# Output stage: more biased sums parked on chip, some residual adds moved from GpSimd to VectorE, and the waits between engines that follow from both

A Trainium2 kernel in raw Bass, reviewed for correctness before it was run.

## The reference

~~~python
import numpy as np
import jax
import jax.numpy as jnp
def _softmax(x, axis=-1):
    return jax.nn.softmax(x, axis=axis)
def _gelu(x):
    return jax.nn.gelu(x, approximate=True)
def _silu(x):
    return jax.nn.silu(x)
def _sigmoid(x):
    return jax.nn.sigmoid(x)
def _layernorm(x, axis=-1, eps=1e-05):
    m = jnp.mean(x, axis=axis, keepdims=True)
    v = jnp.var(x, axis=axis, keepdims=True)
    return (x - m) / jnp.sqrt(v + eps)
def _scatter_add(tgt, idx, src, axis=0):
    return tgt.at[idx].add(src)
def _segment_sum(src, seg, n):
    return jax.ops.segment_sum(src, seg, n)
kernel_name = 'mk_recurrent_d1_jaxref_r4_e008f3'
def setup_inputs(seed: int=0):
    np.random.seed(seed)
    _w = jnp.asarray
    def _L0_attn_setup():
        import jax, jax.numpy as jnp
        import numpy as np
        D_MODEL = 256
        N_STATE = 256
        def _ssm_scan(A, B_x):
            a = jnp.broadcast_to(A, B_x.shape)
            def combine(c1, c2):
                a1, b1 = c1
                a2, b2 = c2
                return (a1 * a2, a2 * b1 + b2)
            _, h = jax.lax.associative_scan(combine, (a, B_x), axis=1)
            return h
        key = jax.random.key(seed)
        k_x, k_A, k_Bw, k_Bb, k_Cw, k_Cb = jax.random.split(key, 6)
        x = jax.random.normal(k_x, (8, 512, D_MODEL), dtype=jnp.float32)
        log_A = jax.random.normal(k_A, (N_STATE,), dtype=jnp.float32) * 0.1 - 1.0
        bnd_B = 1.0 / np.sqrt(D_MODEL)
        B_w = jax.random.uniform(k_Bw, (N_STATE, D_MODEL), minval=-bnd_B, maxval=bnd_B, dtype=jnp.float32)
        B_b = jax.random.uniform(k_Bb, (N_STATE,), minval=-bnd_B, maxval=bnd_B, dtype=jnp.float32)
        bnd_C = 1.0 / np.sqrt(N_STATE)
        C_w = jax.random.uniform(k_Cw, (D_MODEL, N_STATE), minval=-bnd_C, maxval=bnd_C, dtype=jnp.float32)
        C_b = jax.random.uniform(k_Cb, (D_MODEL,), minval=-bnd_C, maxval=bnd_C, dtype=jnp.float32)
        return {'x': x, 'log_A': log_A, 'B_w': B_w, 'B_b': B_b, 'C_w': C_w, 'C_b': C_b}
    _L0_attn_in = _L0_attn_setup()
    def _L0_ffn_setup():
        import jax, jax.numpy as jnp
        import numpy as np
        B, S, H, I, E, TOP_K = (1, 512, 256, 512, 8, 2)
        key = jax.random.key(seed)
        ks = jax.random.split(key, 6)
        x = jax.random.normal(ks[0], (B, S, H), dtype=jnp.float32)
        Wr = jax.random.normal(ks[1], (H, E), dtype=jnp.float32) * (1.0 / np.sqrt(H))
        br = jnp.zeros((E,), dtype=jnp.float32)
        W1 = jax.random.normal(ks[2], (E, H, I), dtype=jnp.float32) * (1.0 / np.sqrt(H))
        W3 = jax.random.normal(ks[3], (E, H, I), dtype=jnp.float32) * (1.0 / np.sqrt(H))
        W2 = jax.random.normal(ks[4], (E, I, H), dtype=jnp.float32) * (1.0 / np.sqrt(I))
        return {'x': x, 'Wr': Wr, 'br': br, 'W1': W1, 'W3': W3, 'W2': W2}
    _L0_ffn_in = _L0_ffn_setup()
    _d = {'L0_attn_x': _L0_attn_in['x'], 'L0_attn_log_A': _L0_attn_in['log_A'], 'L0_attn_B_w': _L0_attn_in['B_w'], 'L0_attn_B_b': _L0_attn_in['B_b'], 'L0_attn_C_w': _L0_attn_in['C_w'], 'L0_attn_C_b': _L0_attn_in['C_b'], 'L0_ffn_Wr': _L0_ffn_in['Wr'], 'L0_ffn_br': _L0_ffn_in['br'], 'L0_ffn_W1': _L0_ffn_in['W1'], 'L0_ffn_W3': _L0_ffn_in['W3'], 'L0_ffn_W2': _L0_ffn_in['W2']}
    _x0 = _d['L0_attn_x']
    _d['L0_attn_x'] = jax.random.normal(jax.random.fold_in(jax.random.key(seed), 1), (8, 1024, 256), dtype=_x0.dtype)
    del _x0
    return _d
def reference(L0_attn_x, L0_attn_log_A, L0_attn_B_w, L0_attn_B_b, L0_attn_C_w, L0_attn_C_b, L0_ffn_Wr, L0_ffn_br, L0_ffn_W1, L0_ffn_W3, L0_ffn_W2):
    def _L0_attn_ref(x, log_A, B_w, B_b, C_w, C_b):
        import jax, jax.numpy as jnp
        import numpy as np
        D_MODEL = 256
        N_STATE = 256
        def _ssm_scan(A, B_x):
            a = jnp.broadcast_to(A, B_x.shape)
            def combine(c1, c2):
                a1, b1 = c1
                a2, b2 = c2
                return (a1 * a2, a2 * b1 + b2)
            _, h = jax.lax.associative_scan(combine, (a, B_x), axis=1)
            return h
        A = jax.nn.sigmoid(log_A)
        B_x = jnp.einsum('btd,nd->btn', x, B_w) + B_b
        h = _ssm_scan(A, B_x)
        y = jnp.einsum('btn,dn->btd', h, C_w) + C_b
        return y
    def _L0_ffn_ref(x, Wr, br, W1, W3, W2):
        import jax, jax.numpy as jnp
        import numpy as np
        B, S, H, I, E, TOP_K = (1, 512, 256, 512, 8, 2)
        logits = jnp.einsum('bsh,he->bse', x, Wr) + br
        routing_weights, expert_indices = jax.lax.top_k(logits, TOP_K)
        routing_weights = jax.nn.softmax(routing_weights, axis=-1)
        c = jnp.sum(jax.nn.one_hot(expert_indices, E, dtype=x.dtype) * routing_weights[..., None], axis=-2)
        gate = jnp.einsum('bsh,ehi->besi', x, W1)
        up = jnp.einsum('bsh,ehi->besi', x, W3)
        h = jax.nn.silu(gate) * up
        y = jnp.einsum('besi,eih->besh', h, W2)
        out = jnp.einsum('bse,besh->bsh', c, y)
        return out
    x = L0_attn_x
    xn = _layernorm(x, axis=-1)
    s = _L0_attn_ref(xn, L0_attn_log_A, L0_attn_B_w, L0_attn_B_b, L0_attn_C_w, L0_attn_C_b)
    g = _silu(_L0_ffn_ref(xn, L0_ffn_Wr, L0_ffn_br, L0_ffn_W1, L0_ffn_W3, L0_ffn_W2))
    x = x + s * g
    return x
_drawn_inputs = setup_inputs
def setup_inputs(seed=0):
    import zlib
    import numpy as np
    out = dict(_drawn_inputs(seed))
    spreads = {'L0_ffn_br': (0.0, 0.293)}
    factors = {'L0_attn_log_A': 64.0, 'L0_attn_B_b': 8.0, 'L0_attn_C_b': 6.491}
    for name, (base, spread) in spreads.items():
        noise = np.random.default_rng([zlib.crc32(name.encode()), seed]).standard_normal(out[name].shape)
        drawn = base * np.exp(spread * noise) if base else spread * noise
        out[name] = jnp.asarray(drawn.astype(out[name].dtype))
    for name, factor in factors.items():
        out[name] = (out[name] * factor).astype(out[name].dtype)
    return out
~~~

## The kernel before

This version passed the check below.

Parts that the change does not touch are left out, as marked.

~~~python
from contextlib import ExitStack, contextmanager
import concourse.bass as bass
from concourse import mybir
P = 128
BATCH, SEQ, D = 8, 1024, 256
E, I = 8, 512
N_STATE = 256
EPS = 1e-5
T = BATCH * SEQ
TILES = T // P
CT = 4
CHUNKS = TILES // CT
CW = CT * P
KD = D // P
ROW = D + 2
KI = I // P
KN = N_STATE // P
TW = 2 * P
PAIR_TILES = 2 * T // TW
ODD_TILES = E - 1
SLOT_TILES = 2 * PAIR_TILES + ODD_TILES + 1
GROUP = 8
assert PAIR_TILES == GROUP * (ODD_TILES + 1)
SWITCH_AT, COLUMN_AT, PAIR_EXPERT_AT, ODD_EXPERT_AT, SWITCHES_AT, PLAN = 0, PAIR_TILES, 136, 145, 153, 154
LOADED_AGAIN = range(4, 16)
PAIRS = 2 * TILES
W_COLS = 2 * KD * I + KI * D
W3_AT, W2_AT = KD * I, 2 * KD * I
W_PARTS = ((0, KD * I), (W3_AT, KD * I), (W2_AT, KI * D))
LO_AT = W2_AT
LN_GROUPS = ((0, 1), (1, 2)) + tuple((c, c + 2) for c in range(2, CHUNKS, 2))
LN_GROUP = [n for n, (a, b) in enumerate(LN_GROUPS) for c in range(a, b)]
SECOND_USE, FIRST_USE = CHUNKS - 2, 4
LOADS_FIRST = 8
DVE_TILES = [(0,) if c % 2 == 0 else () for c in range(CHUNKS - 2)] + [(0, 1), (0, 1, 2)]
POOL_TILES = [(1,) if c % 2 == 0 else (0, 1) for c in range(CHUNKS - 2)] + [(), (3,)]
ACT_TILES = [(2, 3)] * (CHUNKS - 1) + [()]
DVE_DONE, POOL_DONE, ACT_DONE = ([sum(1 for t in of[:c + 1] if t) for c in range(CHUNKS)] for of in (DVE_TILES, POOL_TILES, ACT_TILES))
Q = 32
LOWEST = -3.0e38
XG_RING, Y_RING, OH_RING = 4, 2, 3
LAST_PARTS = ((0, 2 * D, 5), (2 * D, D, 7), (3 * D, D, 0))
S_BANKS = ((0, 1), (2, 3), (4, 6), (5, 7))
HALVES = 2 * (CHUNKS - 1)
PARKED = 3
PLACED = 9
LAST_PREPARED = 24
ZERO_PARTS = 4
BX_ORDER = (0, 1, 2, 3, 6, 4, 5, *range(7, CHUNKS))
BX_EARLY, BX_BEFORE, BX_AFTER = 5, 10, 14
BX_BESIDE = (0, 1, 3, 5, 6, 7, 9, 11)
BX_KEPT_AT = (3, 4, 5, 7, 8, 9, 11, 13)
EARLY_BANKS = (5, 7)
BATCH_TILES = 4
BATCHES = TILES // BATCH_TILES
@contextmanager
def loop(eng, start, end, step):
    with eng.Fori(0, (end - start) // step) as n:
        yield n * step + start
def build(nc, x, log_A, B_w, B_b, C_w, C_b, Wr, br, W1, W3, W2, out):
    f32, f32r, bf16, i32 = mybir.dt.float32, mybir.dt.float32r, mybir.dt.bfloat16, mybir.dt.int32
    ALU, ACT, AX = mybir.AluOpType, mybir.ActivationFunctionType, mybir.AxisListType
    x_v = x.rearrange("b (j p) d -> p (b j) d", p=P)
    out_v = out.rearrange("b (j p) d -> p (b j) d", p=P)
    xn_rows = nc.dram_tensor("xn_rows", [T + TW, ROW], f32).ap()
    xn_v = xn_rows[0:T, 0:D].rearrange("(j p) d -> p j d", p=P)
    weights_v = xn_rows[0:T, D:ROW].rearrange("(j p) k -> p j k", p=P)
    y_rows = nc.dram_tensor("y_rows", [T + TW, D], f32).ap()
    y_v = y_rows[0:T, :].rearrange("(j p) d -> p j d", p=P)
    ctx = ExitStack()
    with ctx:
        def sb(name, shape, dt, where=ctx):
            return where.enter_context(nc.sbuf_tensor(name, shape, dt))
        def sem(name):
            return ctx.enter_context(nc.semaphore(name))
        x_kept = sb("x_kept", [P, LOADED_AGAIN[0] * CT, D], f32)
        h_sb = sb("h_sb", [P, BATCH * KN * SEQ], f32)
        ident = sb("ident", [P, P], f32)
        token_idx = sb("token_idx", [P, SLOT_TILES], i32)
# ... lines 80 to 82 left out
        weights = sb("weights", [P, TILES, 2], f32)
        A_sb = sb("A_sb", [P, KN], f32)
        Bb_sb = sb("Bb_sb", [P, KN], f32)
        late_x = ExitStack()
        x_late = sb("x_late", [P, len(LOADED_AGAIN) * CT, D], f32, late_x)
# ... lines 88 to 99 left out
            zero_bf = sb("zero_bf", [P, 2 * SLOT_TILES], bf16, head)
        with ExitStack() as mid:
            raw = sb("raw", [P, W_COLS], f32, mid)
            W_sb = sb("W_sb", [P, 2 * W_COLS], f32r, mid)
            xg = sb("xg", [P, XG_RING, 2, ROW], f32, mid)
            hbuf = sb("hbuf", [P, KI * TW], f32, mid)
            parts = sb("parts", [P, 5360], f32r, mid)
            y_sb = sb("y_sb", [P, Y_RING, 2, D], f32, mid)
            y_low = sb("y_low", [P, 2, D], f32, mid)
            ident_r = sb("ident_r", [P, P], f32r, mid)
            w_slot = sb("w_slot", [P, SLOT_TILES], f32, mid)
        with ExitStack() as tail:
            Cb_all = sb("Cb_all", [P, D], f32, tail)
            Cw_raw = sb("Cw_raw", [P, KD, N_STATE], f32, tail)
            CwT = sb("CwT", [P, KN * D], f32, tail)
            parked = sb("parked", [P, PARKED * 2 * D], f32, tail)
            pad_to_weights = sb("pad_to_weights", [P, W_COLS - 2 * KN * D - D - PARKED * 2 * D], f32, tail)
            yy = sb("yy", [P, CHUNKS, CT * D], f32, tail)
        late_x.close()
        with ExitStack() as odd:
            odd_raw = sb("odd_raw", [P, W_COLS], f32, odd)
            odd_W = sb("odd_W", [P, 2 * W_COLS], f32r, odd)
            odd_xh = sb("odd_xh", [P, KD * P], f32r, odd)
            odd_xl = sb("odd_xl", [P, KD * P], f32r, odd)
            odd_h = sb("odd_h", [P, I], f32, odd)
            odd_hh = sb("odd_hh", [P, I], f32r, odd)
            odd_hl = sb("odd_hl", [P, I], f32r, odd)
            odd_y = sb("odd_y", [P, D], f32, odd)
            odd_y_low = sb("odd_y_low", [P, D], f32, odd)
            odd_xg = sb("odd_xg", [P, ROW], f32, odd)
        with ExitStack() as planning:
            odd_weights = sb("odd_weights", [P, 3 * W_COLS], f32, planning)
            plan_work = sb("plan_work", [P, 2 * KD * P + 3 * I], f32, planning)
        del pad_to_weights, odd_weights
        def x_of(c):
            first = LOADED_AGAIN[0]
            x_c, at = (x_kept, c) if c < first else (x_late, c - first)
            return x_c[:, at * CT:(at + 1) * CT, :]
        X_STEP, H_STEP = 288, 1040
# ... lines 139 to 151 left out
        def xn_of(c):
            home = c - SECOND_USE + FIRST_USE if c >= SECOND_USE else c
            return h_sb[:, home * CT * D:(home + 1) * CT * D].rearrange("p (t d) -> p t d", t=CT)
        def wait_home(eng, c):
# ... lines 156 to 163 left out
        tab = [scratch[:, n * 512:(n + 1) * 512] for n in range(4)]
        cursor = [(BATCH - 1) * KN * SEQ]
        def late(cols, dt=f32):
            at = cursor[0]
            cursor[0] += cols
            assert cursor[0] <= BATCH * KN * SEQ
            v = h_sb[:, at:at + cols]
            return v if dt == f32 else v.bitcast(dt)
        Bw_raw = xnT[:, CHUNKS - 1, 0, :].rearrange("p (k d) -> p k d", k=KN)
        root, newton = xnT[:, CHUNKS - 1, 1, 0:TILES], xnT[:, CHUNKS - 1, 1, TILES:3 * TILES]
        before = late(P)
# ... lines 175 to 180 left out
        ENDS = PAIRS + 4
# ... lines 182 to 194 left out
        edge_L = one_hot_places(logitsT[:, 0:CW].bitcast(bf16), 2, P)
        edge_R = one_hot_places(logitsT[:, CW:2 * CW].bitcast(bf16), 2, SLOT_TILES) if 2 * SLOT_TILES <= CW else None
        rings = xnT[:, 3:7, :, :].rearrange("p c k n -> p (c k n)").bitcast(bf16)
        L_cols, R_cols = 2 * BATCH_TILES * P, 2 * BATCH_TILES * SLOT_TILES
# ... lines 199 to 207 left out
        EXT = PAIR_TILES + 4
# ... lines 209 to 215 left out
        bank = [ctx.enter_context(nc.psum_tensor(f"bank{n}", [P, 512], f32)) for n in range(8)]
        ps_logitsT, ps_logits = bank[6], bank[4]
        ps_rank, ps_count = bank[5], bank[7]
        ps_edges, ps_hist, ps_cum, ps_val = bank[7], bank[5], bank[6], bank[7]
        ps_gate, ps_up, ps_xT, ps_y = (bank[0], bank[1]), (bank[2], bank[3]), bank[4], (bank[5], bank[7])
        ps_odd = bank[6]
        x_loaded = [sem(f"x_loaded{c}") for c in range(CHUNKS)]
        small_loaded = sem("small_loaded")
        bw_loaded = sem("bw_loaded")
# ... lines 225 to 253 left out
        xg_loaded = [sem(f"xg_loaded{q}") for q in range(XG_RING)]
        xT_psum, xh_ready, xl_ready = sem("xT_psum"), sem("xh_ready"), sem("xl_ready")
        gate_psum, up_psum, silu_ready, h_ready = sem("gate_psum"), sem("up_psum"), sem("silu_ready"), sem("h_ready")
        hh_ready, hl_ready = sem("hh_ready"), sem("hl_ready")
        tile_done, y_low_ready, y_ready = sem("tile_done"), sem("y_low_ready"), sem("y_ready")
        slot_weighed, choice_ready = sem("slot_weighed"), sem("choice_ready")
        y_stored = [sem(f"y_stored{q}") for q in range(Y_RING)]
        scan_done = sem("scan_done")
        c_loaded, CwT_psum = sem("c_loaded"), sem("CwT_psum")
        CwT_ready = sem("CwT_ready")
        y_loaded = [sem(f"y_loaded{c}") for c in range(CHUNKS)]
        s_psum = sem("s_psum")
        g_ready, u_ready, out_ready = sem("g_ready"), sem("u_ready"), sem("out_ready")
        out_stored = sem("out_stored")
        Cb_all_loaded, biased = sem("Cb_all_loaded"), sem("biased")
        last_gated, last_added = sem("last_gated"), sem("last_added")
        def h_half(g0, q):
            return h_sb[:, bass.ds(g0 * SEQ, KN * SEQ)].rearrange("p (m s) -> p m s", m=KN)[:, :, q * CW:(q + 1) * CW]
        def wait_apart(eng, semaphore, value):
            eng.wait_ge(semaphore, value)
            eng.sem_inc(waits_passed, 1)
        def w_part(n, low, of=W_sb):
            at, cols = W_PARTS[n]
            if n == 2:
                return of[:, 2 * at:2 * (at + cols)].rearrange("p (k s d) -> p k s d", k=KI, s=2)[:, :, low, :]
            return of[:, low * LO_AT + at:low * LO_AT + at + cols]
        def raw_part(n, of=raw):
            at, cols = W_PARTS[n]
            return of[:, at:at + cols].rearrange("p (k d) -> p k d", k=KI) if n == 2 else of[:, at:at + cols]
        W_v = (W1.rearrange("e (k p) i -> p e k i", p=P), W3.rearrange("e (k p) i -> p e k i", p=P),
               W2.rearrange("e (k p) d -> p e k d", p=P))
        def load_w(eng, n, e, to=raw):
            at, cols = W_PARTS[n]
            k = W_v[n].shape[2]
            source = W_v[n][:, e, :, :] if isinstance(e, int) else W_v[n][:, bass.ds(e, 1), :, :].rearrange("p e k i -> p (e k) i")
            return eng.dma_start(to[:, at:at + cols].rearrange("p (k i) -> p k i", k=k), source)
        def planned(eng, at, most):
            return eng.value_load(plan[0:1, at:at + 1] if isinstance(at, int) else plan[0:1, bass.ds(at, 1)], min_val=0, max_val=most)
        block = ctx.enter_context(nc.Block())
        @block.sync
        def _(eng):
            def load_x(c):
                eng.dma_start(x_of(c), x_v[:, c * CT:(c + 1) * CT, :]).then_inc(x_loaded[c], 16)
            def store_xn(c):
                wait_xn(eng, c)
# ... lines 299 to 312 left out
                    eng.dma_start(rows[T:T + TW, :].rearrange("(t p) d -> p t d", p=P),
                                  zeros[:, 0:cols].unsqueeze(1).broadcast_to([P, 2, cols])).then_inc(rows_zeroed, 16)
            zero_rows()
            eng.wait_ge(bx_psum, 2 * (BX_ORDER.index(2) + 1))
            for n in range(3):
                if n == 2:
                    eng.wait_ge(rows_zeroed, 16 * (ZERO_PARTS + 2))
                load_w(eng, n, 0).then_inc(raw_loaded[n], 16)
            eng.wait_ge(odd_stored, 16 * ODD_TILES)
            for c in LOADED_AGAIN:
                load_x(c)
            eng.wait_ge(tile_done, PAIR_TILES)
            for q in range(Y_RING):
                eng.wait_ge(y_stored[q], 32 * len(range(q, PAIR_TILES, Y_RING)))
            for c in range(CHUNKS):
                eng.dma_start(yy[:, c, :].rearrange("p (t d) -> p t d", t=CT), y_v[:, c * CT:(c + 1) * CT, :]).then_inc(y_loaded[c], 16)
            for c in range(CHUNKS - 1):
                eng.wait_ge(out_ready, 2 * c + 2)
                eng.dma_start(out_v[:, c * CT:(c + 1) * CT, :], x_of(c)).then_inc(out_stored, 16)
            for n, (at, cols, b) in enumerate(LAST_PARTS):
                t, j = slice(at // D, (at + cols) // D), (CHUNKS - 1) * CT + at // D
                eng.wait_ge(last_added, n + 1)
                eng.dma_start(out_v[:, j:j + cols // D, :], x_of(CHUNKS - 1)[:, t, :]).then_inc(out_stored, 16)
            eng.wait_ge(out_stored, 16 * (CHUNKS - 1 + len(LAST_PARTS)))
        @block.gpsimd
        def _(eng):
            done = [0]
            def link(ins):
                done[0] += 1
                ins.then_inc(pool_step, 1)
                eng.wait_ge(pool_step, done[0])
            for m in (ident, before, edge_step):
                eng.memset(m[:, :], 0.0 if m is ident else 1.0).then_inc(pool_step, 1)
            eng.memset(before_bf, 1.0).then_inc(pool_step, 1)
            eng.memset(ones, 1.0)
# ... lines 348 to 365 left out
            for c in range(CHUNKS):
                wait_apart(eng, rstd_ready, LN_GROUP[c] + 1)
                wait_home(eng, c)
                for t in POOL_TILES[c]:
                    last = eng.tensor_scalar(xn_of(c)[:, t, :], x_of(c)[:, t, :], meanvar[:, c, t, 0:1], rstd[:, c, t:t + 1],
                                             ALU.subtract, ALU.mult)
                if POOL_TILES[c]:
                    last.then_inc(xn_pool_ready, 1)
            eng.wait_ge(bx_psum, 2 * (BX_ORDER.index(2) + 1))
            eng.memset(zeros, 0.0).then_inc(zeros_ready, 1)
            w1, w2 = weights[:, :, 0], weights[:, :, 1]
# ... lines 377 to 454 left out
            def odd_experts():
# ... lines 456 to 459 left out
                link(eng.tensor_scalar(place_of, odds_before, overflow, None, ALU.add))
                link(eng.tensor_scalar(over, place, overflow, None, ALU.is_lt))
                link(eng.tensor_tensor(expert_of, odd_of, place, ALU.mult))
                link(eng.memset(expert_of[:, E - 1:E], 0.0))
                link(eng.tensor_tensor(in_twos(experts), in_twos(over), two_each(owner), ALU.mult))
                link(eng.tensor_tensor(same, place.unsqueeze(2).broadcast_to([P, E, E]), place_of.unsqueeze(1).broadcast_to([P, E, E]), ALU.subtract))
                link(eng.tensor_tensor(same, same, same, ALU.mult))
                link(eng.tensor_scalar(same, same, -1.0, 1.0, ALU.mult, ALU.add))
# ... lines 468 to 470 left out
            def odd_columns():
# ... lines 472 to 474 left out
                link(eng.memset(column_of[:, E - 1:E], 0.0))
                link(eng.tensor_tensor(in_twos(columns), in_twos(place), two_each(odds_until[:, PAIR_TILES:EXT]), ALU.add))
                link(eng.tensor_scalar(columns, columns, 2.0 * PAIR_TILES - unused, None, ALU.add))
                link(eng.tensor_tensor(columns, columns, over, ALU.mult))
# ... lines 479 to 485 left out
            def gather(i):
                column = first_columns[i] if i < XG_RING else planned(eng, COLUMN_AT + i, SLOT_TILES - 2)
                link(eng.tensor_copy(token_at[:, 2 * i:2 * i + 2], token_idx[:, bass.ds(column, 2)]))
                if i == 1:
# ... lines 490 to 500 left out
            def scatter(i):
                wait_apart(eng, y_ready, i + 1)
                if i % GROUP == 0 and i:
                    eng.wait_ge(odd_stored, 16 * (i // GROUP))
                elif i:
                    eng.wait_ge(y_stored[(i - 1) % Y_RING], 32 * ((i - 1) // Y_RING + 1))
                for t, rows in enumerate(tokens(i)):
# ... lines 508 to 518 left out
            eng.wait_ge(rows_zeroed, 16 * (ZERO_PARTS + 2))
            eng.wait_ge(bx_psum, 2 * (BX_ORDER.index(11) + 1))
            eng.wait_ge(w_stored, 16)
            for i in range(XG_RING):
# ... lines 523 to 527 left out
                if i + XG_RING < PAIR_TILES:
                    wait_apart(eng, slot_weighed, i + 1)
                    gather(i + XG_RING)
                if i == 0:
                    odd_experts()
                    odd_columns()
                    eng.wait_ge(odd_plan_ready, 2)
                    odd_gather(0)
                if n == 5 and j + 1 < ODD_TILES:
                    wait_apart(eng, odd_weighed, j + 1)
                    odd_gather(j + 1)
                scatter(i)
                if n == GROUP - 1 and j < ODD_TILES:
                    odd_scatter(j)
            for half in range(HALVES):
                c, at = half // 2, half % 2 * 2 * D
                eng.wait_ge(u_ready, half + 1)
                if c in LOADED_AGAIN:
                    eng.wait_ge(x_loaded[c], 32)
                x_g = x_of(c).rearrange("p t d -> p (t d)")[:, at:at + 2 * D]
                eng.tensor_tensor(x_g, yy[:, c, at:at + 2 * D], x_g, ALU.add).then_inc(out_ready, 1)
        @block.scalar
        def _(eng):
            eng.dma_start(Bw_raw, B_w.rearrange("(k p) d -> p k d", p=P)).then_inc(bw_loaded, 16)
            eng.dma_start(Wr_sb[:, :, :], Wr.rearrange("(k p) e -> p k e", p=P)).then_inc(small_loaded, 16)
            eng.dma_start(A_sb[:, :], log_A.rearrange("(m p) -> p m", p=P), allow_slow_non_contiguous=True).then_inc(small_loaded, 16)
            eng.dma_start(Bb_sb[:, :], B_b.rearrange("(m p) -> p m", p=P), allow_slow_non_contiguous=True).then_inc(small_loaded, 16)
            eng.dma_start(br_sb[:, :], br.rearrange("(a e) -> a e", a=1).broadcast_to([P, E])).then_inc(small_loaded, 16)
            def keep_xnT(c):
                eng.wait_ge(xnT_psum, c + 1)
                for k in range(KD):
                    last = eng.activation(xnT[:, c, k, :], bank[c % 2 * 2 + k][:, :], ACT.Copy)
                last.then_inc(xnT_ready, 1)
            def keep_logits(g):
# ... lines 562 to 570 left out
            def scale_xn(c):
                eng.wait_ge(rstd_ready, LN_GROUP[c] + 1)
                wait_home(eng, c)
                for t in ACT_TILES[c]:
                    last = eng.activation(xn_of(c)[:, t, :], x_of(c)[:, t, :], ACT.Identity,
                                          scale=rstd[:, c, t:t + 1], bias=shift[:, c, t:t + 1])
                if ACT_TILES[c]:
# ... lines 578 to 583 left out
            eng.wait_ge(BwT_psum, 1)
            eng.activation(BwT[:, :, :], bank[5][:, :].rearrange("p (k n) -> p k n", k=KD), ACT.Copy).then_inc(BwT_ready, 1)
            eng.wait_ge(small_loaded, 64)
            eng.activation(Wr_q[:, :, 0:E], Wr_sb[:, :, :], ACT.Copy).then_inc(Wr_ready, 1)
            def keep_bx(pos, m):
                c = BX_ORDER[pos]
                eng.wait_ge(bx_psum, 2 * pos + m + 1)
                if m == 0 and c < SECOND_USE:
                    eng.wait_ge(xn_stored[c // 2], 32)
                    if c // 2 == FIRST_USE // 2:
                        eng.wait_ge(xn_stored[SECOND_USE // 2], 32)
                b = EARLY_BANKS[m] if pos < BX_EARLY else 2 * (pos % 2) + m
                eng.activation(h_half(c // 2 * 2, c % 2)[:, m, :], bank[b][:, :], ACT.Identity,
                               bias=Bb_sb[:, m:m + 1]).then_inc(bx_ready, 1)
            for c in range(1, CHUNKS):
# ... lines 599 to 601 left out
                if c in BX_KEPT_AT:
                    early = BX_KEPT_AT.index(c)
                    keep_bx(early // 2, early % 2)
                if c >= 6 and c % 4 == 2:
# ... lines 606 to 612 left out
            keep_logits(CHUNKS // 4 - 1)
            for m in range(KN):
                keep_bx(BX_EARLY - 1, m)
            for pos in range(BX_EARLY, BX_BEFORE):
# ... lines 617 to 619 left out
                if pos == BX_EARLY + 2:
# ... lines 621 to 623 left out
                    eng.dma_start(weights_v, weights[:, :, :], allow_slow_non_contiguous=True).then_inc(w_stored, 16)
                for m in range(KN):
                    keep_bx(pos, m)
            for pos in range(BX_BEFORE, BX_AFTER):
                for m in range(KN):
                    keep_bx(pos, m)
            def high(n):
# ... lines 631 to 674 left out
            def keep_C():
                eng.wait_ge(CwT_psum, 1)
                eng.activation(CwT[:, :], bank[6][:, :], ACT.Copy).then_inc(CwT_ready, 1)
            def odd_load(j):
                wait_apart(eng, odd_plan_ready, 1)
# ... lines 680 to 768 left out
            for c in range(CHUNKS):
                eng.wait_ge(y_loaded[c], 16)
                eng.activation(yy[:, c, :], yy[:, c, :], ACT.Silu).then_inc(g_ready, 1)
        @block.vector
        def _(eng):
# ... lines 774 to 791 left out
            def moments(c, between):
                eng.wait_ge(x_loaded[c], 16)
                for t in range(CT):
                    last = eng.bn_stats(stats[:, c % 4, t, :], x_of(c)[:, t, :])
# ... lines 796 to 892 left out
            link(eng.tensor_copy(edge, ps_edges[:, :].rearrange("p (g c) -> p g c", g=4)[:, :, 0]))
            def halves(value, value_i, part, lo, hi):
                link(eng.tensor_copy(value_i, value))
                link(eng.tensor_single_scalar(part, value_i, P - 1, ALU.bitwise_and))
# ... lines 897 to 899 left out
            halves(slot_ends, slot_i, part_i, slot_ends_lo, slot_ends_hi)
            def one_hots(out, index, tiles, cols):
                iota = iota_two[:, 0:2 * cols].rearrange("p (c k) -> p c k", k=2).unsqueeze(1).broadcast_to([P, tiles, cols, 2])
                two = index.rearrange("p (n k) -> p n k", k=2).unsqueeze(2).broadcast_to([P, tiles, cols, 2])
# ... lines 904 to 994 left out
            def add_y(i, r, stored):
                for t in range(2):
                    eng.wait_ge(y_low_ready, 2 * i + (t + 1))
                    if stored is not None and t == 0:
                        eng.wait_ge(y_stored[r], stored)
                    last = eng.scalar_tensor_tensor(out=y_sb[:, r, t, :], in0=ps_y[t][:, 0:D], scalar=w_slot[:, bass.ds(2 * i + t, 1)],
                                                    in1=y_low[:, t, :], op0=ALU.mult, op1=ALU.add)
                last.then_inc(y_ready, 1)
            def expert_step(i, n, stored=None, switched=True, w2=True, gate=True, xT=True, odd=None, odd_ended=None):
# ... lines 1004 to 1006 left out
                if w2:
                    add_y(i - 1, 1 - r, stored)
                if odd_ended is not None:
                    odd_add_y(odd_ended)
                if odd is not None:
                    odd_piece(n, odd)
                if not gate:
                    return
                if xT:
# ... lines 1016 to 1025 left out
                h_low(i + 1, 1 - r, 1)
                if odd is not None and n in (2, 3, 4):
                    odd_low(odd, n - 2)
            eng.wait_ge(first_asked, 1)
# ... lines 1030 to 1060 left out
            def scan(i0, n):
                h_b = h_sb[:, bass.ds(i0 * (KN * SEQ // 4), KN * SEQ)]
                at = n * CW
                if n % 2:
                    eng.wait_ge(scan_done, i0 + n)
                eng.tensor_tensor_scan(h_b[:, at:at + CW], A_sb[:, n // 2:n // 2 + 1].broadcast_to([P, CW]),
                                       h_b[:, at:at + CW], h_b[:, at - 1:at] if n % 2 else 0.0,
                                       ALU.mult, ALU.add).then_inc(scan_done, 1)
            def in_ring(n):
# ... lines 1070 to 1074 left out
            with loop(eng, 1, scan_groups, 1) as j:
                for n in range(GROUP):
                    expert_step(j * GROUP + n, n, j * (16 * GROUP) + in_ring(n), odd=j, odd_ended=j - 1 if n == 0 else None)
                    scan(j * GROUP + n // 4 * 4, n % 4)
            with loop(eng, scan_groups, ODD_TILES, 1) as j:
                for n in range(GROUP):
                    expert_step(j * GROUP + n, n, j * (16 * GROUP) + in_ring(n), odd=j, odd_ended=j - 1 if n == 0 else None)
            last = PAIR_TILES - 1
            for n in range(GROUP - 2):
                i = last - 7 + n
                expert_step(i, n, 16 * (i - n) + in_ring(n), odd_ended=ODD_TILES - 1 if n == 0 else None)
            switched = planned(eng, SWITCHES_AT, E - 1)
            expert_step(last - 1, GROUP - 2, 16 * (last - 7) + in_ring(GROUP - 2), xT=False)
            expert_step(last, GROUP - 1, 16 * (last - 7) + in_ring(GROUP - 1), gate=False, xT=False)
            def place(half):
                return half // 2, half % 2 * 2 * D, S_BANKS[half // 2 % 4][half % 2]
            def biased_sum(half):
                b = place(half)[2]
                return parked[:, half * 2 * D:(half + 1) * 2 * D] if half < PARKED else bank[b][:, :]
            def add_bias(half):
                b = place(half)[2]
                eng.wait_ge(s_psum, half + 1)
                eng.tensor_tensor(biased_sum(half).rearrange("p (t d) -> p t d", d=D), bank[b][:, :].rearrange("p (t d) -> p t d", d=D),
                                  Cb_all[:, :].unsqueeze(1).broadcast_to([P, 2, D]), ALU.add).then_inc(biased, 1)
            def apply(half):
                c, at, _ = place(half)
                two = yy[:, c, at:at + 2 * D]
                eng.wait_ge(g_ready, c + 1)
                eng.wait_ge(biased, half + 1)
                eng.tensor_tensor(two, two, biased_sum(half), ALU.mult).then_inc(u_ready, 1)
            def last_rows(at, cols):
                return x_of(CHUNKS - 1).rearrange("p t d -> p (t d)")[:, at:at + cols]
            def prepare_last():
                eng.wait_ge(g_ready, CHUNKS)
                weighed = parked[:, 0:CT * D]
                link(eng.tensor_tensor(weighed.rearrange("p (t d) -> p t d", d=D), yy[:, CHUNKS - 1, :].rearrange("p (t d) -> p t d", d=D),
                                       Cb_all[:, :].unsqueeze(1).broadcast_to([P, CT, D]), ALU.mult))
                eng.wait_ge(x_loaded[CHUNKS - 1], 32)
                link(eng.tensor_tensor(last_rows(0, CT * D), weighed, last_rows(0, CT * D), ALU.add))
            def apply_last(n):
                at, cols, b = LAST_PARTS[n]
                part = yy[:, CHUNKS - 1, at:at + cols]
                eng.wait_ge(s_psum, HALVES + n + 1)
                eng.tensor_tensor(part, part, bank[b][:, 0:cols], ALU.mult).then_inc(last_gated, 1)
            def add_last(n):
                at, cols, _ = LAST_PARTS[n]
                eng.wait_ge(last_gated, n + 1)
                eng.tensor_tensor(last_rows(at, cols), yy[:, CHUNKS - 1, at:at + cols], last_rows(at, cols), ALU.add).then_inc(last_added, 1)
            for n in (1, 2):
                wait_apart(eng, raw_loaded[n], switched * 16 + 32)
            eng.wait_ge(Cb_all_loaded, 16)
            for half in range(2):
                add_bias(half)
            add_y(last, 1, 16 * (last - 7) + in_ring(GROUP))
            for half in range(2, PLACED):
                add_bias(half)
            ahead = PLACED
            for half in range(HALVES - 1):
                apply(half)
                if half == LAST_PREPARED:
                    prepare_last()
                if ahead < HALVES and (half % 2 and half > 1 or ahead <= half + 2):
                    add_bias(ahead)
                    ahead += 1
            apply_last(0)
            apply(HALVES - 1)
            add_last(0)
            for n in range(1, len(LAST_PARTS)):
                apply_last(n)
                add_last(n)
        @block.tensor
        def _(eng):
            eng.wait_ge(consts_ready, 1)
            eng.wait_ge(bw_loaded, 16)
            for k in range(KD):
                for n in range(KN):
                    last = eng.transpose(bank[5][:, (k * KN + n) * P:(k * KN + n + 1) * P], Bw_raw[:, n, k * P:(k + 1) * P], ident[:, :])
            last.then_inc(BwT_psum, 1)
            def transpose_xn(c):
                wait_xn(eng, c)
                if c >= 2:
                    eng.wait_ge(xnT_ready, c - 1)
                for k in range(KD):
                    for t in range(CT):
                        last = eng.transpose(bank[c % 2 * 2 + k][:, t * P:(t + 1) * P], xn_of(c)[:, t, k * P:(k + 1) * P], ident[:, :])
                last.then_inc(xnT_psum, 1)
            def router(g):
                eng.wait_ge(xnT_ready, 4 * g + 4)
                if g:
                    eng.wait_ge(logitsT_ready, g)
                else:
                    eng.wait_ge(Wr_ready, 1)
                for k in range(KD):
# ... lines 1168 to 1179 left out
            def bx_half(pos, m, between=lambda n: None, ks=range(KD)):
# ... lines 1181 to 1184 left out
                if 0 < pos < BX_EARLY:
                    eng.wait_ge(bx_ready, 2 * pos + m - 1)
                elif pos >= BX_EARLY + 2:
                    eng.wait_ge(bx_ready, 2 * pos + m - 3)
                b = EARLY_BANKS[m] if pos < BX_EARLY else 2 * (pos % 2) + m
                for k in ks:
                    last = eng.matmul(bank[b][:, :], BwT[:, k, m * P:(m + 1) * P], xnT[:, c, k, :], start=k == 0, stop=k == KD - 1)
                    if k == KD - 1:
                        last.then_inc(bx_psum, 1)
                    between(m * KD + k)
            def make_bx(pos, between=lambda n: None):
                for m in range(KN):
                    bx_half(pos, m, between)
            def rank(part, a, b):
# ... lines 1199 to 1202 left out
            for c in range(CHUNKS):
# ... lines 1204 to 1206 left out
                if c in BX_BESIDE:
                    early = BX_BESIDE.index(c)
                    bx_half(early // 2, early % 2)
                if c >= 4 and c % 4 == 0:
# ... lines 1211 to 1286 left out
            def down(i, r, first=False):
                eng.wait_ge(hl_ready, 2 * i + 2)
                if first:
                    eng.wait_ge(h_ready, 3)
                else:
                    eng.wait_ge(y_ready, i)
                for t in range(2):
# ... lines 1294 to 1299 left out
            def odd_transpose_x(j):
                eng.wait_ge(odd_xg_loaded, 16 * j + 16)
                if not isinstance(j, int) or j:
                    eng.wait_ge(odd_y_ready, j)
                for k in range(KD):
                    last = eng.transpose(ps_odd[:, k * P:(k + 1) * P].bitcast(f32r), odd_xg[:, k * P:(k + 1) * P].bitcast(f32r), ident_r[:, :])
                last.then_inc(odd_xT_psum, 1)
            def odd_gate_up(j, half):
                if half:
                    eng.wait_ge(odd_h_ready, 2 * j + 1)
                else:
                    eng.wait_ge(odd_xl_ready, j + 1)
                    eng.wait_ge(odd_w_low, 3 * j + 2)
# ... lines 1313 to 1335 left out
            def odd_piece(n, j):
                if n == 3:
                    odd_transpose_x(j)
                elif n in (4, 5):
                    odd_gate_up(j, n - 4)
                elif n == 6:
                    odd_transpose_h(j)
                elif n == 7:
                    odd_down(j)
            def transpose_C():
                eng.wait_ge(c_loaded, 16)
                eng.wait_ge(odd_y_ready, ODD_TILES)
                for m in range(KN):
                    for k in range(KD):
                        last = eng.transpose(bank[6][:, m * D + k * P:m * D + (k + 1) * P], Cw_raw[:, k, m * P:(m + 1) * P], ident[:, :])
                last.then_inc(CwT_psum, 1)
            eng.wait_ge(ident_r_ready, 1)
# ... lines 1353 to 1369 left out
            with loop(eng, 1, ODD_TILES, 1) as j:
                for n in range(GROUP):
                    step(j, n)
                    odd_piece(n, j)
            last = PAIR_TILES - 1
            for n in range(GROUP - 2):
                step(ODD_TILES, n)
            gate(last)
            up(last)
            transpose_C()
            down(last - 1, 0)
            def states_out(c):
                h_g = h_half(c // 2 * 2, c % 2)
                for n, (at, cols, b) in enumerate(LAST_PARTS if c == CHUNKS - 1 else ((0, 2 * D, S_BANKS[c % 4][0]), (2 * D, 2 * D, S_BANKS[c % 4][1]))):
                    reused = 2 * (CHUNKS - len(S_BANKS)) if n == 2 else 2 * (c - len(S_BANKS)) + n
                    if reused >= PARKED:
                        eng.wait_ge(u_ready, reused + 1)
                    elif reused >= 0:
                        eng.wait_ge(biased, reused + 1)
                    for t in range(at // D, (at + cols) // D):
                        o = bank[b][:, t * D - at:(t + 1) * D - at]
                        for m in range(KN):
                            last = eng.matmul(o, h_g[:, m, t * P:(t + 1) * P], CwT[:, m * D:(m + 1) * D],
                                              start=m == 0, stop=m == KN - 1)
                    last.then_inc(s_psum, 1)
            eng.wait_ge(scan_done, 4 * BATCH)
            eng.wait_ge(CwT_ready, 1)
            eng.wait_ge(silu_ready, 2 * PAIR_TILES)
            states_out(0)
            down(last, 1)
            for c in range(1, CHUNKS):
# ... lines 1401 to 1403 left out
_INS = ["L0_attn_x", "L0_attn_log_A", "L0_attn_B_w", "L0_attn_B_b", "L0_attn_C_w", "L0_attn_C_b",
        "L0_ffn_Wr", "L0_ffn_br", "L0_ffn_W1", "L0_ffn_W3", "L0_ffn_W2"]
def kernel(**inputs):
# ... lines 1407 to 1411 left out
    for name in _INS:
        a = np.ascontiguousarray(inputs[name])
        arrays[name] = a
        args.append(nc.dram_tensor(name, a.shape, mybir.dt.from_np(a.dtype), kind="ExternalInput").ap())
    out = nc.dram_tensor("out", [BATCH, SEQ, D], mybir.dt.float32, kind="ExternalOutput").ap()
# ... lines 1417 to 1419 left out
~~~

## The change

The change frees PSUM banks earlier in the output stage by parking the biased state sums of the first eight halves in SBUF instead of three. Two sums stay in `parked`; six go into chunks 11 to 13 of `yy`, whose loads are held until those sums have been used. It also takes every second half from 21 on away from GpSimd: VectorE forms the gated product in place in the PSUM bank and adds x itself, counted by the new semaphore `x_added`.

~~~diff
--- before.py
+++ after.py
@@ -41,9 +41,11 @@
 XG_RING, Y_RING, OH_RING = 4, 2, 3
 LAST_PARTS = ((0, 2 * D, 5), (2 * D, D, 7), (3 * D, D, 0))
 S_BANKS = ((0, 1), (2, 3), (4, 6), (5, 7))
 HALVES = 2 * (CHUNKS - 1)
-PARKED = 3
+PARKED, PARKED_LOW = 8, 2
+PARKED_IN = range(11, 14)
+ON_DVE = range(21, HALVES, 2)
 PLACED = 9
 LAST_PREPARED = 24
 ZERO_PARTS = 4
 BX_ORDER = (0, 1, 2, 3, 6, 4, 5, *range(7, CHUNKS))
@@ -111,10 +113,10 @@
         with ExitStack() as tail:
             Cb_all = sb("Cb_all", [P, D], f32, tail)
             Cw_raw = sb("Cw_raw", [P, KD, N_STATE], f32, tail)
             CwT = sb("CwT", [P, KN * D], f32, tail)
-            parked = sb("parked", [P, PARKED * 2 * D], f32, tail)
-            pad_to_weights = sb("pad_to_weights", [P, W_COLS - 2 * KN * D - D - PARKED * 2 * D], f32, tail)
+            parked = sb("parked", [P, PARKED_LOW * 2 * D], f32, tail)
+            pad_to_weights = sb("pad_to_weights", [P, W_COLS - 2 * KN * D - D - PARKED_LOW * 2 * D], f32, tail)
             yy = sb("yy", [P, CHUNKS, CT * D], f32, tail)
         late_x.close()
         with ExitStack() as odd:
             odd_raw = sb("odd_raw", [P, W_COLS], f32, odd)
@@ -265,14 +267,16 @@
         s_psum = sem("s_psum")
         g_ready, u_ready, out_ready = sem("g_ready"), sem("u_ready"), sem("out_ready")
         out_stored = sem("out_stored")
         Cb_all_loaded, biased = sem("Cb_all_loaded"), sem("biased")
-        last_gated, last_added = sem("last_gated"), sem("last_added")
+        last_gated, last_added, x_added = sem("last_gated"), sem("last_added"), sem("x_added")
         def h_half(g0, q):
             return h_sb[:, bass.ds(g0 * SEQ, KN * SEQ)].rearrange("p (m s) -> p m s", m=KN)[:, :, q * CW:(q + 1) * CW]
         def wait_apart(eng, semaphore, value):
             eng.wait_ge(semaphore, value)
             eng.sem_inc(waits_passed, 1)
+        def added_by_pool(halves):
+            return sum(half not in ON_DVE for half in range(halves))
         def w_part(n, low, of=W_sb):
             at, cols = W_PARTS[n]
             if n == 2:
                 return of[:, 2 * at:2 * (at + cols)].rearrange("p (k s d) -> p k s d", k=KI, s=2)[:, :, low, :]
@@ -324,11 +328,15 @@
             eng.wait_ge(tile_done, PAIR_TILES)
             for q in range(Y_RING):
                 eng.wait_ge(y_stored[q], 32 * len(range(q, PAIR_TILES, Y_RING)))
             for c in range(CHUNKS):
+                if c == PARKED_IN[0]:
+                    eng.wait_ge(u_ready, PARKED)
                 eng.dma_start(yy[:, c, :].rearrange("p (t d) -> p t d", t=CT), y_v[:, c * CT:(c + 1) * CT, :]).then_inc(y_loaded[c], 16)
             for c in range(CHUNKS - 1):
-                eng.wait_ge(out_ready, 2 * c + 2)
+                eng.wait_ge(out_ready, added_by_pool(2 * c + 2))
+                if 2 * c + 1 in ON_DVE:
+                    eng.wait_ge(x_added, ON_DVE.index(2 * c + 1) + 1)
                 eng.dma_start(out_v[:, c * CT:(c + 1) * CT, :], x_of(c)).then_inc(out_stored, 16)
             for n, (at, cols, b) in enumerate(LAST_PARTS):
                 t, j = slice(at // D, (at + cols) // D), (CHUNKS - 1) * CT + at // D
                 eng.wait_ge(last_added, n + 1)
@@ -539,8 +547,10 @@
                 scatter(i)
                 if n == GROUP - 1 and j < ODD_TILES:
                     odd_scatter(j)
             for half in range(HALVES):
+                if half in ON_DVE:
+                    continue
                 c, at = half // 2, half % 2 * 2 * D
                 eng.wait_ge(u_ready, half + 1)
                 if c in LOADED_AGAIN:
                     eng.wait_ge(x_loaded[c], 32)
@@ -1089,9 +1099,14 @@
             def place(half):
                 return half // 2, half % 2 * 2 * D, S_BANKS[half // 2 % 4][half % 2]
             def biased_sum(half):
                 b = place(half)[2]
-                return parked[:, half * 2 * D:(half + 1) * 2 * D] if half < PARKED else bank[b][:, :]
+                if half >= PARKED:
+                    return bank[b][:, :]
+                if half < PARKED_LOW:
+                    return parked[:, half * 2 * D:(half + 1) * 2 * D]
+                at = (half - PARKED_LOW) % 2 * 2 * D
+                return yy[:, PARKED_IN[(half - PARKED_LOW) // 2], at:at + 2 * D]
             def add_bias(half):
                 b = place(half)[2]
                 eng.wait_ge(s_psum, half + 1)
                 eng.tensor_tensor(biased_sum(half).rearrange("p (t d) -> p t d", d=D), bank[b][:, :].rearrange("p (t d) -> p t d", d=D),
@@ -1100,9 +1115,15 @@
                 c, at, _ = place(half)
                 two = yy[:, c, at:at + 2 * D]
                 eng.wait_ge(g_ready, c + 1)
                 eng.wait_ge(biased, half + 1)
-                eng.tensor_tensor(two, two, biased_sum(half), ALU.mult).then_inc(u_ready, 1)
+                eng.tensor_tensor(biased_sum(half) if half in ON_DVE else two, two, biased_sum(half), ALU.mult).then_inc(u_ready, 1)
+            def add_x(half):
+                c, at, b = place(half)
+                x_g = x_of(c).rearrange("p t d -> p (t d)")[:, at:at + 2 * D]
+                eng.wait_ge(x_loaded[c], 32)
+                eng.wait_ge(u_ready, half + 1)
+                eng.tensor_tensor(x_g, bank[b][:, :], x_g, ALU.add).then_inc(x_added, 1)
             def last_rows(at, cols):
                 return x_of(CHUNKS - 1).rearrange("p t d -> p (t d)")[:, at:at + cols]
             def prepare_last():
                 eng.wait_ge(g_ready, CHUNKS)
@@ -1135,11 +1156,14 @@
                     prepare_last()
                 if ahead < HALVES and (half % 2 and half > 1 or ahead <= half + 2):
                     add_bias(ahead)
                     ahead += 1
+                if half in ON_DVE:
+                    add_x(half)
             apply_last(0)
             apply(HALVES - 1)
             add_last(0)
+            add_x(HALVES - 1)
             for n in range(1, len(LAST_PARTS)):
                 apply_last(n)
                 add_last(n)
         @block.tensor
@@ -1381,9 +1405,11 @@
             def states_out(c):
                 h_g = h_half(c // 2 * 2, c % 2)
                 for n, (at, cols, b) in enumerate(LAST_PARTS if c == CHUNKS - 1 else ((0, 2 * D, S_BANKS[c % 4][0]), (2 * D, 2 * D, S_BANKS[c % 4][1]))):
                     reused = 2 * (CHUNKS - len(S_BANKS)) if n == 2 else 2 * (c - len(S_BANKS)) + n
-                    if reused >= PARKED:
+                    if reused in ON_DVE:
+                        eng.wait_ge(x_added, ON_DVE.index(reused) + 1)
+                    elif reused >= PARKED:
                         eng.wait_ge(u_ready, reused + 1)
                     elif reused >= 0:
                         eng.wait_ge(biased, reused + 1)
                     for t in range(at // D, (at + cols) // D):
~~~

## The check

The check is the build for the chip, then a run in the instruction-level simulator with its race detector on. The run must end, and the outputs must be finite and agree with the reference within bounds. The ways it can end:

A. it passes
B. a data race: two accesses to the same memory (SBUF, PSUM or DRAM) that nothing orders, a PSUM bank conflict among them
C. a semaphore race: a wait that different increments can meet, or an increment or clear that is not ordered with a wait and can change what the wait sees
D. deadlock or hang: instructions wait on each other for ever, whether the build finds the cycle, the simulator stops, or the run times out
E. NaN or inf turns up in an output or on the way
F. wrong values: finite, but they differ from the reference by more than the check allows
G. a read of memory that was never written or still holds another tile's data, or an access out of bounds
H. the build refuses the kernel: no space, an operand or instruction that the hardware rules do not allow, or a check of the builder such as low-precision accumulation
I. the chip stops the program with an error

## The review, before the run

**Parked space in `yy` (riskiest).** `yy` starts where `W_sb` starts: 256+512+512+1024+768 = 3072 columns = `W_COLS`. In the earlier layout, `W_sb` ends at column 6144, `xg` at 8208, `hbuf` at 9232, `parts` at 14592. Chunks 11 to 13 are columns 11264 to 14336, wholly inside `parts`. They do not touch `y_sb`, `y_low` or `w_slot`, which are still live.
- Halves 2 to 7 map to chunks 11, 11, 12, 12, 13, 13, with no overlap.
- They are written by `for half in range(2, PLACED)`, after `add_y(last, ...)`. That call waits `y_low_ready` up to `2 * last + 2` and reads the finished `ps_y`, so `down(last, 1)` has finished reading its operands.
- Halves 0 and 1 are written before that point and stay in `parked`, on the old `raw` space, behind the unchanged `raw_loaded` waits.

**Reload of chunks 11 to 13.** Sync now has `eng.wait_ge(u_ready, PARKED)` before chunk 11. `u_ready` is raised only by `apply`, in order, so 8 means halves 0 to 7 have been read. Those halves need only `y_loaded[0..3]`, whose loads are issued earlier, so there is no cycle. Silu waits `y_loaded[c]`, so it never sees parked data.

**Bank reuse below 8.** For c = 4 to 7, `reused` is 0 to 7 and PE waits `biased`. By then `add_bias` has moved the sum out of the bank, and `apply` reads SBUF. From `reused` = 8 on, PE waits `u_ready` or `x_added`.

**Halves on VectorE.** `ON_DVE` is 21, 23, 25, 27, 29, in banks 6, 7, 1, 3, 6.
- `apply` waits `biased` and writes the product into the bank.
- `add_x` waits `u_ready >= half + 1` (same-engine read after write) and `x_loaded[c] >= 32`; c = 10 to 14 are all loaded twice.
- Bank 6 is reused by half 29, with `reused` = 21 and `x_added >= 1`.
- Bank 7 is reused by last part 1, with `reused` = 23 and `x_added >= 2`.
- Last parts 0 and 2 reuse halves 22 and 24 and keep `u_ready >= 23` and `>= 25`.
- Halves 25, 27 and 29 have no later user.

**Order on VectorE.** `ahead` goes 9 to 13 at halves 3, 5, 7, 9, 11; from half 12 on, iteration h adds bias h+2.
- At half 21, `add_bias(23)` precedes `add_x(21)`. It needs `states_out(11)`, which waits `u_ready >= 16`: already met.
- `add_bias(29)` at half 27 needs `x_added >= 1`, met at half 21.
- `apply_last(1)` needs `x_added >= 2`, met at half 23.
- `add_x(29)` follows `apply(29)`. No cycle found.

**Output counts.** Pool skips five halves and raises `out_ready` 25 times. `added_by_pool(2 * c + 2)` is 21 at c = 10 and 25 at c = 14. Sync also waits `x_added` 1 to 5 for c = 10 to 14. Pool and VectorE write disjoint 512-column halves of `x_of(c)`.

**`prepare_last`.** It uses `parked[:, 0:CT*D]`, 1024 columns, exactly the new size, at half 24, long after halves 0 and 1 were applied.

**Operand rules.** Each new `tensor_tensor` has at most one PSUM input, which is the limit the Trainium skill's PSUM page gives for VectorE. Its PSUM output is fp32, and all operands start at partition 0.

**Numerics.** Same products and sums in fp32; only the engine and the place change.

**Least trust.** The views inside `parts` and the producers of `y_low_ready` are among the lines left out. If an engine outside the chain to `y_low_ready` still used columns 2032 to 5104 of `parts`, the parked writes would race. The visible users (xh, xl, hh, hl, as far as the code shows) are consumed by `gate`, `up` and `down` of the last tile, which that chain covers.

Chances: A 91%, B 4%, C 1%, D 1.5%, E 0.3%, F 1%, G 0.4%, H 0.6%, I 0.2%.

Forecast: A

## The result

The version passed the check. It also gave the right result on a Trainium2 chip.

## Which parts matter

Each of these was run through the same check:

- the change without its part at lines 275 to 330 (from `def w_part(n, low, of=W_sb):`) of the kernel before: failed with a data race ("RaceCondition: Single-core race (core 0) / WRITE(yy) without proper synchronization with prior op WRITE(yy) which is DVE instruction #1013, but this WRITE is only synchronized with DVE instructions through #1012. The current op is SDMA packets on HWDGE queue of SP (qSPDynamicHW) engines 0,1,2,3,4,5,6,7,8,9,10,11,12,13,14,15 (#64 on engine 0). / Prior Instruction I-10410 : DVE TensorTensor wait:S[s_psum]>=3 out=[dt.float32@yy_set+11264:[[16384, 128], [1, 512]]] in=[dt.float32@bank2_set:[[512, 128], [1, 512]], dt.float32@Cb_all_set:[[256, 128], [0, 2], [1,")

## Why

**Parked sums against the reload of `yy`.** This is the one place where a run with a part left out decides. `add_bias` for halves 2 to 7 writes `yy[:, PARKED_IN[(half - PARKED_LOW) // 2], at:at + 2 * D]`, and sync later loads real rows into the same chunks. The hold is `if c == PARKED_IN[0]: eng.wait_ge(u_ready, PARKED)`. `u_ready` is raised only by `apply`, in order, so 8 means that halves 0 to 7 have been written and read.

Without the part that holds this wait, the check reported a data race on `yy`. The earlier write waits `s_psum>=3` and starts at `yy_set+11264`. Since `add_bias` waits `half + 1`, this is half 2; 11264 = 11 * 1024 is the first column of chunk 11; and `bank2` is half 2's bank.

The load was "only synchronized with DVE instructions through #1012", and the racing write is #1013. That fits the code. Of the older waits, `y_stored` reaches back through the last scatter to `y_ready` (what raises `tile_done` is not printed), which the last instruction of `add_y(last, ...)` raises, and the next VectorE arithmetic is `add_bias(2)`. That #1012 belongs to `add_y` is inferred.

**No cycle through the hold.** Sync issues chunks 0 to 10 before it waits. On VectorE, `apply(0)` to `apply(7)` need `g_ready` up to 4, which rests on `y_loaded` of chunks 0 to 3. `add_bias(9)` and `add_bias(10)` come between them and need PE. In the code shown, PE waits for `biased` of 2 and 3 there, and nine halves are biased before `apply(0)`. Had the hold stood before chunk 0, sync would wait for `apply(7)`, while `apply(0)` waits for a load further down sync's own stream (not run).

**Choice of chunks.** `yy` starts at `W_sb`, so chunks 11 to 13 (columns 11264 to 14336) lie inside `parts` (9232 to 14592). The parked writes follow `add_y(last, ...)`, and the passing run found no race there. Chunk 14 would reach into `y_sb` at 14592, which the last scatter may still read (not run).

**Banks used in place.** For halves 21, 23, 25, 27 and 29, `apply` writes the product into the bank and `add_x` reads it after `eng.wait_ge(u_ready, half + 1)`. PE reuses bank 6 (half 21) in `states_out(14)` and bank 7 (half 23) in the last chunk. It now waits `x_added` of 1 and 2. With the old `u_ready` wait, PE could overwrite the product before `add_x` had read it (not run).

**Output counts.** GpSimd skips five of 30 halves, so `out_ready` ends at 25. `added_by_pool(2 * c + 2)` gives 21 at c = 10 and 25 at c = 14, and sync also waits `x_added` 1 to 5. The old count would ask for 26 at c = 12, which never comes.

**What stays open.** The part left out contained both the hold and the new output counts. The message names only the `yy` race, so the effect of the old counts is not shown by a run. The PE waits on `x_added` and the wait inside `add_x` were not taken out one by one.

## On a chip

A simulator pass alone leaves real timing open: the Trainium skill's PSUM page says that two engines in the same bank and quadrant at once raise an error and can return wrong data on the chip. For this version a Trainium2 run gave the right result, which closes that for the run made. That run does not cover other timings.

## The review in hindsight

The forecast was right. The deciding step was to set the parked writes against the reload and name the hold: "Sync now has `eng.wait_ge(u_ready, PARKED)` before chunk 11", with `u_ready` raised only by `apply` in order. The run without that part failed at exactly this pair, the `add_bias` write at column 11264 of `yy` and the sync load.

The layout sum was also what was needed: it placed chunks 11 to 13 inside `parts` and clear of `y_sb`. The bank and count checks (25 increments, 21 at c = 10, `x_added` 1 and 2 on PE) agree with the code.

One real gap is small. "Those halves need only `y_loaded[0..3]`" passes over `add_bias(9)` and `add_bias(10)`, which stand between `apply(3)` and `apply(7)` on VectorE and need PE results. The review names both sides elsewhere (`ahead` at halves 3 and 5, PE's `biased` waits for c = 4 to 7) but does not join them to the cycle check. They close, because in the code shown PE waits for `biased` of 2 and 3 there.

## What to carry to other kernels

When a buffer that a later DMA will fill is borrowed as scratch, find the wait in the DMA's own stream that follows the last read of the scratch. Older waits may reach only to the instruction just before the first scratch write, as the run without the hold showed. Then follow that new wait back through every instruction ahead of the one it waits for, to see that none needs a load issued after it. When work moves from one engine to another, recount every wait on the old engine's semaphore.
